# A change to a kernel

A Trainium2 kernel in raw Bass. Each change is traced through the code before it is run; then its result is given, and at the end why.

## The inputs

From the reference program:

~~~python
kernel_name = 'mk_lm_tower_d2_tok_ids1024_r4_85170c'
~~~

The reference program's inputs, by name, type and shape:

~~~text
x: int32 [8, 1024]
L0_tok_embed_table: float32 [64, 256]
L0_tok_conv_w: float32 [256, 256, 4]
L0_tok_conv_b: float32 [256]
L0_tok_norm_w: float32 [256]
L0_attn_conv_w: float32 [512, 256, 3]
L0_attn_conv_b: float32 [512]
L0_attn_in_w: float32 [512, 512]
L0_attn_in_b: float32 [512]
L0_attn_A_log: float32 [512, 16]
L0_attn_Dskip: float32 [512]
L0_attn_dt_w: float32 [512, 512]
L0_attn_dt_b: float32 [512]
L0_attn_Bp_w: float32 [16, 512]
L0_attn_Bp_b: float32 [16]
L0_attn_Cp_w: float32 [16, 512]
L0_attn_Cp_b: float32 [16]
L0_attn_out_w: float32 [256, 512]
L0_attn_out_b: float32 [256]
L0_ffn_gate_W: float32 [256, 4]
L0_ffn_gate_b: float32 [4]
L0_ffn_W1: float32 [4, 256, 256]
L0_ffn_b1: float32 [4, 256]
L0_ffn_g1: float32 [4, 256]
L0_ffn_be1: float32 [4, 256]
L0_ffn_W2: float32 [4, 256, 256]
L0_ffn_b2: float32 [4, 256]
L0_ffn_g2: float32 [4, 256]
L0_ffn_be2: float32 [4, 256]
L1_attn_W_qkv: float32 [256, 768]
L1_attn_W_o: float32 [256, 256]
L1_ffn_tile_sigs: float32 [8, 32]
L1_ffn_W: float32 [8, 256, 256]
L1_ffn_b: float32 [8, 256]
~~~

## The kernel

This version passes the check below. Parts that the changes do not touch are left out, as marked.

~~~python
from contextlib import ExitStack
import numpy as np
import concourse.bass as bass
from concourse import mybir
ALU = mybir.AluOpType
ACT = mybir.ActivationFunctionType
F32 = mybir.dt.float32
BF16 = mybir.dt.bfloat16
I32 = mybir.dt.int32
AX_X = mybir.AxisListType.X
P = 128
B = 8
S = 1024
D = 256
NT = S // P
DC = D // P
HALF = 512
NH = S // HALF
# ... lines 19 to 23 left out
K3 = 3
NE = 4
HEADS = 16
DH = 16
QUADS = HEADS // 4
TILES = 8
# ... lines 30 to 35 left out
        self.sem, self.per_batch, self.start = sem, per_batch, start
    def at(self, b, n):
        return b * self.per_batch + (n + self.start)
class Chain:
    def __init__(self, eng, signal, base):
        self.eng, self.sem, self.base, self.n = eng, signal.sem, base, 0
# ... lines 42 to 56 left out
MAX_UNITS = by_heads(MAX_GROUPS, 1)
PROB_UNITS = by_heads(PROB_GROUPS, 2)
RAW = len(MAX_UNITS)
UNITS = len(PROB_UNITS)
# ... lines 61 to 63 left out
SLOTS = 2
LAG = SLOTS
# ... lines 66 to 75 left out
LEAD = 2
SORTED = NT + TILES - 1
# ... lines 78 to 84 stand in the diff
def made_before(k, by_pool):
    return sum(made == by_pool for made in BY_POOL[:k])
# ... lines 87 to 95 left out
def turn_plan(g):
    plan = []
    for n in range(UNITS + LAG):
        side = []
# ... lines 100 to 103 left out
        if n == HALF_UNITS + LAG + 1:
            side.append(("y", g, 0))
        if g + 1 < QUADS and n == (RAW - EARLY) // 2 + 1:
            side.append(("rows", g + 1, 0))
        early = 2 * (n - (UNITS + LAG)) + EARLY
        if g + 2 < QUADS and early >= 0:
# ... lines 110 to 121 stand in the diff
    with ExitStack() as ctx:
        def sb(name, shape, dt=F32):
            return ctx.enter_context(nc.sbuf_tensor(name, shape, dt))
        def signal(name, per_batch=0, start=0):
            return Signal(ctx.enter_context(nc.semaphore(name)), per_batch, start)
        ident = sb("ident", [P, P])
# ... lines 128 to 132 left out
        vocab_col = sb("vocab_col", [P, 1])
        norm_w = sb("norm_w", [P, D])
        table = sb("table", [P, 3, 2, 2 * D], BF16)
        rms_eps = sb("rms_eps", [P, 1])
# ... lines 137 to 158 left out
        w_o = sb("w_o", [P, DC, D])
# ... lines 160 to 171 left out
        xn = sb("xn", [P, NT, D])
        xT = sb("xT", [P, DC, S + 2])
        stats = sb("stats", [P, NT, 6])
        mv = sb("mv", [P, NT, 2])
        deviation = sb("deviation", [P, NT])
        rstd = sb("rstd", [P, NT])
# ... lines 178 to 190 left out
        buf_u = sb("buf_u", [P, EC * S])
        buf_delta = sb("buf_delta", [P, EC * S])
        buf_du = sb("buf_du", [P, EC * S])
        buf_y = sb("buf_y", [P, EC * S])
        buf_decay = sb("buf_decay", [P, EC * S])
        buf_scan = sb("buf_scan", [P, 4 * S])
# ... lines 197 to 203 left out
        token_rows = xn[:, :, :].rearrange("p i n -> p (i n)")
# ... lines 205 to 225 left out
        best = buf_y[:, 3456:3456 + NT]
        taken = buf_y[:, 3472:3472 + NT]
        is_best = buf_y[:, 3488:3488 + NT * TILES].rearrange("p (i t) -> p i t", t=TILES)
        pe_full = buf_du[0:PDIM, 0:S]
# ... lines 230 to 242 stand in the diff
        tok_scale = sb("tok_scale", [P, NT])
        u = buf_u[:, :].rearrange("p (c s) -> p c s", c=EC)
        delta = buf_delta[:, :].rearrange("p (c s) -> p c s", c=EC)
        du = buf_du[:, :].rearrange("p (c s) -> p c s", c=EC)
# ... lines 247 to 274 left out
        sorted_h = buf_decay[:, 0:SORTED * D].rearrange("p (j n) -> p j n", n=D)
# ... lines 276 to 286 left out
        sorted_h_dram = nc.dram_tensor("sorted_h_dram", (SORTED * P, D), F32, kind="Internal").ap()
        sorted_out_dram = nc.dram_tensor("sorted_out_dram", (SORTED * P, D), F32, kind="Internal").ap()
        c_dram = nc.dram_tensor("c_rows_dram", (NS, S), F32, kind="Internal").ap()
        qk_dram = nc.dram_tensor("qk_parts", (4, SHIFT, P, S), BF16, kind="Internal").ap()
        ps = ctx.enter_context(nc.psum_tensor("ps", [P, 8, HALF], F32))
# ... lines 292 to 304 left out
        y_bank = ps[:, 6:8, :].rearrange("p r s -> p (r s)")
        def tile_bank(i):
# ... lines 307 to 312 stand in the diff
        table_in = signal("table_in")
        conv_in_sem = signal("conv_in_sem")
# ... lines 315 to 321 left out
        trig_in = signal("trig_in", 16)
        moe_w_in = signal("moe_w_in", 16)
        early_w_in = signal("early_w_in", 16, start=16)
# ... lines 325 to 332 stand in the diff
        sorted_turned = signal("sorted_turned", SORTED)
        sorted_copied = signal("sorted_copied", SORTED)
        sorted_mm = signal("sorted_mm", SORTED)
        sorted_added = signal("sorted_added", SORTED)
# ... lines 337 to 356 stand in the diff
        u_ready = signal("u_ready", EC)
        dt_mm = signal("dt_mm", EC * NH)
# ... lines 359 to 418 left out
        side_read = signal("side_read", len(SIDE))
        max_ready = signal("max_ready", QUADS)
        rows_placed = [signal(f"rows_placed{g}", 16 * 4) for g in range(QUADS)]
        score_mm = signal("score_mm", UNITS * QUADS)
# ... lines 423 to 429 left out
        h_ready = signal("h_ready", NT // 2, start=NT // 2)
        h_sent = signal("h_sent", 16 * NT, start=16 * NT)
# ... lines 432 to 455 left out
        def alone(eng):
            eng.sem_inc(passed.sem, 1)
# ... lines 458 to 460 left out
        def _(sp):
# ... lines 462 to 464 left out
            def place_quad(b, g):
                for r, which in enumerate((Q_PARTS, K_PARTS)):
                    for m, t in enumerate(which):
                        src = qk_dram[2 * (g // 2) + r, t].rearrange("(q j d) s -> q d j s", q=2, j=4)[g % 2]
                        sp.dma_start(stack[g % STACKS][r][DH * m:DH * (m + 1), :, :], src).then_inc(placed[g].sem, 16)
            def place_rows(b, g):
                sp.wait_ge(side_read.sem, side_read.at(b, SIDE["rows", g, 0] + 1))
                for j in range(4):
                    sp.dma_start(stack[g % STACKS][0][STACK:STACK + SHIFT, j, :],
                                 max_rows[SHIFT * j:SHIFT * (j + 1), g % 2, :]).then_inc(rows_placed[g].sem, 16)
# ... lines 475 to 482 left out
            load(conv_loads, conv_in_sem)
            sp.wait_ge(ids_clear.sem, 1)
# ... lines 485 to 491 stand in the diff
                cols = part.shape[-1]
                sp.dma_start(w_sorted[:, first * DC * D:first * DC * D + cols], part).then_inc(w_saved.sem, 16)
            sp.wait_ge(w_saved.sem, 16 * 4)
            sp.wait_ge(prep_mm.sem, PREP_MM)
# ... lines 496 to 502 stand in the diff
                third = SORTED // 3
                for r in range(3):
                    sp.wait_ge(sorted_added.sem, sorted_added.at(b, third * (r + 1)))
                    sp.dma_start(sorted_out_dram[third * P * r:third * P * (r + 1)].rearrange("(j p) n -> p j n", p=P),
                                 sorted_out[:, third * r:third * (r + 1), :]).then_inc(sorted_out_saved.sem, 16)
            def store(b, to):
                sp.wait_ge(gathered.sem, gathered.at(b, 16 * NT))
# ... lines 510 to 516 stand in the diff
                alone(sp)
                sp.wait_ge(bc_split.sem, bc_split.at(b, 1))
                alone(sp)
# ... lines 520 to 561 left out
                place_rows(b, 0)
                place_rows(b, 1)
# ... lines 564 to 576 stand in the diff
            sp.wait_ge(stored.sem, stored.at(B, 16))
        @block.gpsimd
        def _(pool):
            for s in (scan_ready, read_out, y_added, drive_pooled, h_ready, early_w_in,
                      qk_turned, *parts_out, *placed):
                pool.sem_inc(s.sem, s.start)
            pool.memset(ids[:, :, 0:TAPS - 1], -1).then_inc(ids_clear.sem, 1)
            pool.memset(xT[:, :, 0:1], 0.0).then_inc(preset.sem, 1)
            pool.memset(xT[:, :, S + 1:S + 2], 0.0).then_inc(preset.sem, 1)
# ... lines 586 to 588 left out
            pool.memset(rms_eps[:, :], RMS_EPS).then_inc(preset.sem, 1)
# ... lines 590 to 598 left out
            for j in range(SORTED):
                at = slice(j % 4 * DC * D, (j % 4 + 1) * DC * D)
                if j < EARLY_W:
                    dst = w_stream[:, j * DC * D:(j + 1) * DC * D]
                elif j < EARLY_W + 4:
                    dst = mid_w_first[:, at]
                else:
                    dst = end_w_first[j // 2 % 2][:, j % 2 * DC * D:(j % 2 + 1) * DC * D]
# ... lines 607 to 609 left out
            def gather_out(b):
                pool.wait_ge(sorted_out_saved.sem, sorted_out_saved.at(b, 16 * 3))
                alone(pool)
                for i in range(NT):
                    pool.indirect_dma_start(final_h[:, i, :], None, sorted_out_dram,
# ... lines 615 to 625 stand in the diff
                    pool.wait_ge(b_copied.sem, b_copied.at(b, at + 1))
                    pool.wait_ge(scan_ready.sem, scan_ready.at(b, k + 1 - RING))
                    nc.gpsimd.tensor_tensor(drive[k % RING], du[:, SCAN_TILES[k][0], :], b_rows[:, at % 2, :],
                                            ALU.mult).then_inc(drive_pooled.sem, 1)
                def finish_delta(c, part):
                    if part == 0:
                        pool.wait_ge(sp_ln.sem, sp_ln.at(b, c + 1))
                        nc.gpsimd.tensor_tensor(delta[:, c, :], delta[:, c, :], du[:, c, :],
                                                ALU.add).then_inc(delta_ready.sem, 1)
                    else:
                        pool.wait_ge(delta_ready.sem, delta_ready.at(b, c + 1))
                        nc.gpsimd.tensor_tensor(du[:, c, :], delta[:, c, :], u[:, c, :],
                                                ALU.mult).then_inc(du_rest.sem, 1)
# ... lines 639 to 647 left out
                for s in range(STEPS):
                    e, p = s // (NT // 2), s % (NT // 2)
                    tiles = slice(2 * p, 2 * p + 2)
# ... lines 651 to 685 left out
                for i in range(NT):
                    if i % 2 == 0:
                        pool.wait_ge(h_ready.sem, h_ready.at(b, i // 2 + 1))
                        alone(pool)
                    pool.indirect_dma_start(sorted_h_dram,
                                            bass.IndirectOffsetOnAxis(ap=slot[:, i:i + 1], axis=0),
                                            h[:, i, :], None).then_inc(h_sent.sem, 16)
            gather_out(B)
        @block.scalar
        def _(act):
# ... lines 696 to 699 left out
            for n in range(K3 * DC):
                act.wait_ge(prep_mm.sem, RANK_MM + n + 1)
                nc.scalar.activation(conv_in[:, (0, 1, 3)[n // DC], n % DC, :], ps[:, n % 4, :],
# ... lines 703 to 709 stand in the diff
                nc.scalar.activation(dst, src, ACT.Sqrt, bias=eps[:, 0:1], scale=scale).then_inc(done.sem, 1)
            def norm_root(b, norm, p):
                tiles = slice(2 * p, 2 * p + 2)
                act.wait_ge(ln_stats.sem, ln_stats.at(b, norm * NT // 2 + p + 1))
                root(deviation[:, tiles], mv[:, tiles, 1], 1.0, ln_eps, ln_dev)
            def norm_and_turn(b, norm, k, begun=0):
                for kind, p in (("root", 0), ("root", 1), ("root", 2), ("copy", 0), ("root", 3), ("copy", 1),
                                ("copy", 2), ("copy", 3))[begun:]:
                    if kind == "root":
                        norm_root(b, norm, p)
# ... lines 720 to 726 stand in the diff
                if j >= 2:
                    act.wait_ge(sorted_mm.sem, sorted_mm.at(b, j - 1))
                nc.scalar.activation(sorted_T[:, j % 2, :, :],
                                     ps[:, 4 + 2 * (j % 2), 0:D].rearrange("p (c s) -> p c s", c=DC),
# ... lines 731 to 746 stand in the diff
                    if m == 0:
                        act.wait_ge(u_mm.sem, u_mm.at(b, n + 1))
# ... lines 749 to 755 stand in the diff
                    turned += ROUTE_STEPS.get(n, 0)
                    if m == len(MINIMAL) - 1:
# ... lines 758 to 871 left out
                for g in range(QUADS):
                    for k, (i, t0, cols, diag, heads) in enumerate(PROB_UNITS):
                        n = g * UNITS + k
                        act.wait_ge(score_mm.sem, score_mm.at(b, n + 1))
                        if n >= PROBS:
                            act.wait_ge(pv_done.sem, pv_done.at(b, n + 1 - PROBS))
# ... lines 878 to 883 stand in the diff
                            if g > 0:
                                act.wait_ge(side_mm.sem, side_mm.at(b, SIDE["y", g - 1, done] + 1))
# ... lines 886 to 892 stand in the diff
        @block.tensor
        def _(pe):
            mm = nc.tensor.matmul
# ... lines 896 to 926 left out
            pe.wait_ge(prep_act.sem, 2 + K3 * DC)
# ... lines 928 to 932 left out
            def route_step(b, s):
                if s < SORTED:
# ... lines 935 to 937 left out
                    for c in range(DC):
                        last = nc.tensor.transpose(ps[:, 4 + 2 * (s % 2), c * P:(c + 1) * P],
                                                   sorted_x[:, s % 4, c * P:(c + 1) * P], ident[:, :])
                    last.then_inc(sorted_turned.sem, 1)
                if s > 0:
# ... lines 943 to 948 stand in the diff
                        pe.wait_ge(sorted_added.sem, sorted_added.at(b, j - 1))
                    product = ps[:, 5 + 2 * (j % 2), 0:D]
                    mm(product, pick_tile[:, j, :], b_parts[:, :], start=True, stop=False)
                    pe.wait_ge(sorted_copied.sem, sorted_copied.at(b, j + 1))
                    for c in range(DC):
# ... lines 954 to 994 stand in the diff
                        pe.wait_ge(u_sum.sem, u_sum.at(b, n - 3))
                    for c in range(DC):
                        last = mm(ps[:, m, :], conv_in[:, j, c, f * P:(f + 1) * P], differences[:, j, c, :],
# ... lines 998 to 1002 left out
                pe.wait_ge(sorted_added.sem, sorted_added.at(b, SORTED))
# ... lines 1004 to 1064 left out
                for k in range(TILES_IN_SCAN):
# ... lines 1066 to 1069 left out
                    for c, first in ((2, 1), (3, SINGLE // 2)):
                        if first <= k < first + 4:
                            part = k - first
# ... lines 1073 to 1183 left out
                def side_unit(kind, g, k):
                    at = SIDE[kind, g, k]
                    bank = side_bank(at)
# ... lines 1187 to 1203 left out
                    elif kind == "rows":
# ... lines 1205 to 1207 left out
                        row_bank = ps[0:4 * SHIFT, bank, :].bitcast(BF16)
                        for i in range(NT):
# ... lines 1210 to 1215 stand in the diff
                            last = nc.tensor.transpose(ps[:, bank, i * P:(i + 1) * P],
                                                       y_sum[:, k, i * P:(i + 1) * P], ident[:, :])
# ... lines 1218 to 1220 left out
                for g in range(QUADS):
                    q, key = stack[g % STACKS]
                    for n in range(UNITS + LAG):
                        if n < UNITS:
# ... lines 1225 to 1229 left out
                            if g * UNITS + n >= SLOTS:
                                pe.wait_ge(prob_ready.sem, prob_ready.at(b, g * UNITS + n + 1 - SLOTS))
# ... lines 1232 to 1255 left out
                        for unit in PLANS[g][n]:
                            side_unit(*unit)
                for unit in LAST:
# ... lines 1259 to 1268 stand in the diff
                route_step(B, s)
        @block.vector
        def _(dve):
            tt, ts = nc.vector.tensor_tensor, nc.vector.tensor_scalar
# ... lines 1273 to 1355 left out
            src = table_f
            for part in range(3):
                dst = table[:, part, :, :].rearrange("p c n -> p (c n)")
                own.step(nc.vector.tensor_copy(dst, src))
                own.settle()
                if part < 2:
                    own.step(tt(table_r, src, dst, ALU.subtract))
                    own.settle()
                    src = table_r
# ... lines 1365 to 1391 left out
            def layer_norm_phase(b, k, prepare, p):
                if p < NT // 2:
# ... lines 1394 to 1397 left out
                    dve.drain()
                    for i in (2 * p, 2 * p + 1):
                        last = nc.vector.bn_aggr(mv[:, i, :], stats[:, i, :])
                    last.then_inc(ln_stats.sem, 1)
                if p > 0:
                    pair = slice(2 * p - 2, 2 * p)
                    dve.wait_ge(ln_dev.sem, ln_dev.at(b, k * NT // 2 + p))
                    nc.vector.reciprocal(rstd[:, pair], deviation[:, pair]).then_inc(ln_rstd.sem, 1)
                    dve.wait_ge(ln_rstd.sem, ln_rstd.at(b, k * NT // 2 + p))
                    for i in (2 * p - 2, 2 * p - 1):
                        ts(xn[:, i, :], h[:, i, :], mv[:, i, 0:1], rstd[:, i:i + 1], ALU.subtract,
                           ALU.mult).then_inc(ln_norm.sem, 1)
            def layer_norm(b, k, prepare):
# ... lines 1411 to 1432 stand in the diff
                dve.wait_ge(sorted_root.sem, sorted_root.at(b, 1))
                nc.vector.reciprocal(sorted_rstd[:, :], sorted_dev[:, :]).then_inc(sorted_rec.sem, 1)
# ... lines 1435 to 1437 left out
            def finish_sorted(b, j):
                dve.wait_ge(sorted_mm.sem, sorted_mm.at(b, j + 1))
                tt(sorted_out[:, j, :], ps[:, 5 + 2 * (j % 2), 0:D], sorted_h[:, j, :],
                   ALU.add).then_inc(sorted_added.sem, 1)
                if j + 4 < SORTED:
                    normalise_sorted(b, j + 4)
            def add_products(b, n):
# ... lines 1445 to 1449 left out
                if m == 1:
# ... lines 1451 to 1453 left out
                    tt(partial_odd, partial[:, f % 2, :], ps[:, m, :], ALU.subtract).then_inc(u_sum.sem, 1)
                    dve.wait_ge(u_sum.sem, u_sum.at(b, n))
                    tt(partial[:, f % 2, :], partial[:, f % 2, :], ps[:, m, :], ALU.add).then_inc(u_sum.sem, 1)
                elif m == 2:
                    dve.wait_ge(u_sum.sem, u_sum.at(b, n))
                    tt(even, partial[:, f % 2, :], ps[:, m, :], ALU.add).then_inc(u_sum.sem, 1)
                else:
# ... lines 1461 to 1495 stand in the diff
                            finish_sorted(b, s - 1)
                    done += ROUTE_STEPS.get(n, 0)
                dve.drain()
                dve.wait_ge(bc_mm.sem, bc_mm.at(b, 1))
                ts(bc_full, ps[0:NH * 2 * NS, 4, :], bc_b[:, 0:1], None, ALU.add)
                dve.drain()
                nc.vector.tensor_copy(bc_part[:, 0, :], bc_full)
                dve.drain()
                tt(bc_rest, bc_full, bc_part[:, 0, :], ALU.subtract)
                dve.drain()
                nc.vector.tensor_copy(bc_part[:, 1, :], bc_rest)
                dve.drain()
# ... lines 1508 to 1557 left out
                def add_product(made):
                    def add(p):
# ... lines 1560 to 1647 left out
                for n in range(4):
# ... lines 1649 to 1653 left out
                    for r, dst in enumerate((plain, swapped)):
                        bank = 4 * (n % 2) + 2 * r
# ... lines 1656 to 1670 left out
                def side_unit(kind, g, k):
                    at = SIDE[kind, g, k]
                    bank = side_bank(at)
                    dve.wait_ge(side_mm.sem, side_mm.at(b, at + 1))
                    if kind == "raw":
                        i, s0, cols, diag, heads = MAX_UNITS[k]
                        nc.vector.tensor_reduce(part_max[:, i, s0 // HALF, heads[0]:heads[-1] + 1],
                                                raw_view(bank, cols, heads), AX_X, ALU.max)\
# ... lines 1679 to 1684 stand in the diff
                    else:
                        y4 = ps[:, bank, :].rearrange("p (i j d) -> p i j d", i=NT // NH, j=4)
                        nc.vector.reciprocal(den_rec[:, k, :, :], y4[:, :, :, DH]).then_inc(den_ready.sem, 1)
                        dve.wait_ge(den_ready.sem, den_ready.at(b, NH * g + k + 1))
                        tiles = slice(k * (NT // NH), (k + 1) * (NT // NH))
                        tt(y_tok[:, tiles, 4 * DH * g:4 * DH * (g + 1)].rearrange("p i (j d) -> p i j d", j=4),
                           y4[:, :, :, 0:DH], den_rec[:, k, :, :].unsqueeze(3).to_broadcast([P, NT // NH, 4, DH]),
                           ALU.mult).then_inc(side_read.sem, 1)
                def minus_maxima(g, at):
                    dve.wait_ge(side_read.sem, side_read.at(b, at + 1))
# ... lines 1695 to 1697 left out
                    dve.drain()
                    ts(neg_max[:, full:NT, :], part_max[:, full:NT, 0, :], -1.0, None, ALU.mult)
                    for part in range(SHIFT):
                        dve.drain()
                        last = nc.vector.tensor_copy(max_parts[:, :, :, part], neg_max[:, :, :])
                        if part < SHIFT - 1:
                            dve.drain()
                            tt(neg_max[:, :, :], neg_max[:, :, :], max_parts[:, :, :, part], ALU.subtract)
                    last.then_inc(max_ready.sem, 1)
                for k, unit in enumerate(FIRST):
                    side_unit(*unit)
# ... lines 1709 to 1726 stand in the diff
SCORE_MM, TABLE_MM, RANK_MM = 1, 2, 3
PREP_MM = RANK_MM + K3 * DC + 1
# ... lines 1729 to 1805 left out
    for part in range(3):
# ... lines 1807 to 1828 left out
~~~

## The check

Each version is built for the chip and then run in the instruction-level simulator with its race detector on. The run must end, and the outputs must be finite and agree with the reference within bounds. A version can fail by a data race, a semaphore race, a deadlock, NaN or inf, wrong values, a read of memory that it has not written, or a refusal by the build. The simulator fills memory that was never written with NaN and refuses most reads of bytes that still belong to an earlier tile.

## Change 1, to the kernel above

~~~diff
--- before.py
+++ after.py
@@ -78,7 +78,10 @@
 EARLY_W = 8
 MINIMAL = (1, 2, 0, 3)
 PRODUCTS = EC * len(MINIMAL)
-ROUTE_STEPS = {5: 2, 6: 2, 7: 2, 8: 2, 9: 2, 10: 2, 11: 1, 12: 1, 13: 1, 14: 1}
+ROUTE_STEPS = {12: 1, 13: 2, 14: 3, 15: 10}
+KEEP_AT = 4
+STATS_AT = (8, 9, 10)
+BEGIN_AT = 11
 POOL_STATES = (3, 6, 9)
 SCAN_TILES = [(k // NS, k % NS) for k in range(TILES_IN_SCAN)]
 BY_POOL = [n in POOL_STATES for c, n in SCAN_TILES]
@@ -110,12 +113,19 @@
             side += [("raw", g + 2, early), ("raw", g + 2, early + 1)]
         plan.append(side)
     return plan
+TOKENS = [(QUADS - 2, UNITS + LAG - 5 + i) for i in range(5)] + [(QUADS - 1, n) for n in (0, 2, 3)]
+WORDS_AT = 15
+SQUARES = {1: (0, 1), 2: (2, 3), 3: (4,), 4: (5,), 5: (6,), 6: (7,)}
+ROOT_AT = 6
+SCALE_AT = 8
 VALUES = 8
 FIRST = [("raw", 0, k) for k in range(RAW)] + [("rows", 0, 0)] + [("raw", 1, k) for k in range(EARLY)]
 PLANS = [turn_plan(g) for g in range(QUADS)]
+for i, (g, n) in enumerate(TOKENS):
+    PLANS[g][n].append(("tokens", 0, i))
 LAST = [("y", QUADS - 1, 1)]
 SIDE = {unit: k for k, unit in enumerate(FIRST + [u for plan in PLANS for side in plan for u in side] + LAST)}
-assert len(SIDE) == QUADS * (RAW + 1 + NH)
+assert len(SIDE) == QUADS * (RAW + 1 + NH) + NT
 def side_bank(at):
     return 4 + at % 4 if at < RAW else at % 2
 def build(nc, a, out):
@@ -230,13 +240,19 @@
         bias_f = buf_du[0:BIAS_ROWS, S:S + (2 * NE + 1) * D].rearrange("p (r n) -> p r n", n=D)
         bias_part = buf_y[0:BIAS_ROWS, S:S + (2 * NE + 1) * D // 2].bitcast(BF16).rearrange("p (r n) -> p r n", n=D)
         ids = buf_scan[:, 0:2 * S].bitcast(I32).rearrange("p (c s) -> p c s", c=2)
-        onehot = buf_y[:, 0:S].bitcast(BF16).rearrange("p (c s) -> p c s", c=2)
-        trig = buf_delta[:, :].rearrange("p (i n) -> p i n", i=NT)
+        onehot_first = buf_y[:, 0:S].bitcast(BF16).rearrange("p (c s) -> p c s", c=2)
+        onehot = buf_scan[:, 3 * S:4 * S].bitcast(BF16).rearrange("p (c s) -> p c s", c=2)
+        trig_first = buf_delta[:, :].rearrange("p (i n) -> p i n", i=NT)
+        trig = buf_y[:, :].rearrange("p (i n) -> p i n", i=NT)
+        next_h = buf_delta[:, 0:NT * D].rearrange("p (i n) -> p i n", i=NT)
+        next_xn = buf_delta[:, NT * D:2 * NT * D].rearrange("p (i n) -> p i n", i=NT)
+        yT = buf_u[:, 0:DC * S].rearrange("p (c s) -> p c s", c=DC)
         taps_sum = token_rows[:, 0:DC * E].rearrange("p (c n) -> p c n", c=DC)
         differences = buf_du[:, :].rearrange("p (j c s) -> p j c s", j=K3 + 1, c=DC)
         partial = buf_y[:, 2 * S + 2 * D:2 * S + 2 * D + 2 * HALF].rearrange("p (r s) -> p r s", r=2)
         partial_odd = buf_y[:, 2 * S + 2 * D + 2 * HALF:4 * S]
-        rotated = buf_du[:, 0:1024].rearrange("p (r n) -> p r n", r=2)
+        rotated_first = buf_du[:, 0:1024].rearrange("p (r n) -> p r n", r=2)
+        rotated = buf_scan[:, 0:1024].rearrange("p (r n) -> p r n", r=2)
         squares = buf_du[:, 1024:1024 + NT * D].rearrange("p (i n) -> p i n", i=NT)
         square_sum = sb("square_sum", [P, NT])
         tok_rms = sb("tok_rms", [P, NT])
@@ -307,6 +323,8 @@
             return ps[:, i // 2, (i % 2) * D:(i % 2 + 1) * D]
         def tap(j):
             return xT[:, :, j // 2 * 2:j // 2 * 2 + S].rearrange("p c (s r) -> p c s r", r=2)[:, :, :, j % 2]
+        def raw_tokens(i):
+            return xT[:, i // 4, 1 + i % 4 * D:1 + (i % 4 + 1) * D]
         def span(i):
             return slice(1 + i * P, 1 + (i + 1) * P)
         route_in = signal("route_in")
@@ -325,8 +343,8 @@
         late_w_in = signal("late_w_in", 16)
         w_gathered = signal("w_gathered")
         w_saved = signal("w_saved")
-        sorted_in = signal("sorted_in", 16)
-        sorted_stats = signal("sorted_stats", 1)
+        sorted_in = [signal(f"sorted_in{r}", 16) for r in range(3)]
+        sorted_stats = signal("sorted_stats", 3)
         sorted_root = signal("sorted_root", 1)
         sorted_rec = signal("sorted_rec", 1)
         sorted_norm = signal("sorted_norm", SORTED)
@@ -337,20 +355,20 @@
         sorted_out_saved = signal("sorted_out_saved", 16 * 3)
         gathered = signal("gathered", 16 * NT)
         onehot_done = signal("onehot_done", 2)
-        tok_mm = signal("tok_mm", NT)
-        tok_rot = signal("tok_rot", NT)
+        tok_mm = signal("tok_mm")
+        tok_rot = signal("tok_rot")
         tok_sum = signal("tok_sum", NT)
         tok_sq = signal("tok_sq", NT)
-        tok_root = signal("tok_root", NT // 2)
-        tok_rec = signal("tok_rec", NT // 2)
+        tok_root = signal("tok_root", 1)
+        tok_rec = signal("tok_rec", 1)
+        h_kept = signal("h_kept", 1)
         ln_stats = signal("ln_stats", 3 * NT // 2)
         ln_dev = signal("ln_dev", 3 * NT // 2)
         ln_rstd = signal("ln_rstd", 3 * NT // 2)
         ln_norm = signal("ln_norm", 3 * NT)
         ln_turned = signal("ln_turned", 4 * NT // 2)
         xT_ready = signal("xT_ready", 4 * NT // 2)
-        taps_dve = signal("taps_dve", 2)
-        taps_pool = signal("taps_pool", 2)
+        taps_dve = signal("taps_dve", K3 + 1)
         u_mm = signal("u_mm", PRODUCTS)
         first_copied = signal("first_copied", EC)
         u_sum = signal("u_sum", PRODUCTS)
@@ -485,7 +503,7 @@
             load_ids(0)
             load(rest_loads, rest_in)
             sp.wait_ge(prep_mm.sem, TABLE_MM)
-            sp.dma_start(trig, a["c_trig"]).then_inc(trig_in.sem, 16)
+            sp.dma_start(trig_first, a["c_trig"]).then_inc(trig_in.sem, 16)
             sp.wait_ge(w_gathered.sem, 16 * SORTED)
             for first, part in ((0, w_stream[:, :]), (EARLY_W, mid_w_first), (EARLY_W + 4, end_w_first[0]),
                                 (EARLY_W + 6, end_w_first[1])):
@@ -496,7 +514,11 @@
             sp.wait_ge(prep_dve.sem, PREP_DVE)
             def load_sorted(b):
                 sp.wait_ge(h_sent.sem, h_sent.at(b, 0))
-                sp.dma_start(sorted_h, sorted_h_dram.rearrange("(j p) n -> p j n", p=P)).then_inc(sorted_in.sem, 16)
+                third = SORTED // 3
+                for r in range(3):
+                    sp.dma_start(sorted_h[:, third * r:third * (r + 1), :],
+                                 sorted_h_dram[third * P * r:third * P * (r + 1)].rearrange("(j p) n -> p j n", p=P))\
+                      .then_inc(sorted_in[r].sem, 16)
             def load_late_w():
                 sp.dma_start(late_w, w_sorted[:, EARLY_W * DC * D:]).then_inc(late_w_in.sem, 16)
             def save_sorted(b):
@@ -510,7 +532,7 @@
                 sp.dma_start(to.rearrange("(i p) n -> p i n", p=P), final_h).then_inc(stored.sem, 16)
             with sp.Fori(0, B) as b:
                 load_sorted(b)
-                sp.wait_ge(tok_rot.sem, tok_rot.at(b, NT))
+                sp.wait_ge(h_kept.sem, h_kept.at(b, 1))
                 load_late_w()
                 save_sorted(b)
                 sp.wait_ge(read_out.sem, read_out.at(b, 0))
@@ -564,13 +586,13 @@
                 sp.wait_ge(score_mm.sem, score_mm.at(b, UNITS))
                 place_quad(b, 3)
                 place_rows(b, 2)
-                place_rows(b, 3)
-                sp.wait_ge(score_mm.sem, score_mm.at(b, 3 * UNITS))
+                sp.wait_ge(score_mm.sem, score_mm.at(b, 2 * UNITS))
                 sp.dma_start(trig, a["c_trig"]).then_inc(trig_in.sem, 16)
                 sp.wait_ge(ids_clear.sem, ids_clear.at(b, 2))
                 load_ids(b + 1)
+                place_rows(b, 3)
             load_sorted(B)
-            sp.wait_ge(trig_in.sem, trig_in.at(B, 16))
+            sp.wait_ge(xT_ready.sem, xT_ready.at(B, NT // 2))
             load_late_w()
             save_sorted(B)
             store(B, out[B - 1])
@@ -615,11 +637,6 @@
                                             bass.IndirectOffsetOnAxis(ap=slot[:, i:i + 1], axis=0))\
                         .then_inc(gathered.sem, 16)
             with pool.Fori(0, B) as b:
-                pool.wait_ge(xT_ready.sem, xT_ready.at(b, NT // 2))
-                alone(pool)
-                for j in (0, 3):
-                    nc.gpsimd.tensor_tensor(differences[:, j, :, :], tap(1 if j else 0), tap(3 if j else 2),
-                                            ALU.subtract).then_inc(taps_pool.sem, 1)
                 gather_out(b)
                 def pool_drive(k):
                     at = made_before(k, True)
@@ -703,7 +720,8 @@
                                      ACT.Copy).then_inc(prep_act.sem, 1)
             def copy_turned(b, k, p):
                 act.wait_ge(ln_turned.sem, ln_turned.at(b, k * 4 + p + 1))
-                nc.scalar.activation(xT[:, :, 1 + 2 * P * p:1 + 2 * P * (p + 1)],
+                dst = yT[:, :, 2 * P * p:2 * P * (p + 1)] if k == 3 else xT[:, :, 1 + 2 * P * p:1 + 2 * P * (p + 1)]
+                nc.scalar.activation(dst,
                                      ps[:, 6 + p % 2, :].rearrange("p (c s) -> p c s", c=DC),
                                      ACT.Copy).then_inc(xT_ready.sem, 1)
             def root(dst, src, scale, eps, done):
@@ -720,7 +738,7 @@
                     else:
                         copy_turned(b, k, p)
             def sorted_deviation(b):
-                act.wait_ge(sorted_stats.sem, sorted_stats.at(b, 1))
+                act.wait_ge(sorted_stats.sem, sorted_stats.at(b, 3))
                 root(sorted_dev[:, :], sorted_mv[:, :, 1], 1.0, ln_eps, sorted_root)
             def sorted_copy(b, j):
                 act.wait_ge(sorted_turned.sem, sorted_turned.at(b, j + 1))
@@ -731,16 +749,22 @@
                                      ACT.Copy).then_inc(sorted_copied.sem, 1)
             act.wait_ge(prep_dve.sem, PREP_DVE)
             act.wait_ge(w_saved.sem, 16 * 4)
+            def square_tokens(b, i, scratch, src):
+                act.wait_ge(tok_sum.sem, tok_sum.at(b, i + 1))
+                nc.scalar.activation(scratch, src, ACT.Square,
+                                     accum_out=square_sum[:, i:i + 1]).then_inc(tok_sq.sem, 1)
+            def token_root(b):
+                act.wait_ge(tok_sq.sem, tok_sq.at(b, NT))
+                alone(act)
+                root(tok_rms[:, :], square_sum[:, :], 1.0 / D, rms_eps, tok_root)
+            for i in range(NT):
+                square_tokens(0, i, squares[:, i, :], xn[:, i, :])
+            token_root(0)
+            for p in range(NT // 2):
+                norm_root(0, 0, p)
+            for p in range(NT // 2):
+                copy_turned(0, 0, p)
             with act.Fori(0, B) as b:
-                for i in range(NT):
-                    act.wait_ge(tok_sum.sem, tok_sum.at(b, i + 1))
-                    nc.scalar.activation(squares[:, i, :], xn[:, i, :], ACT.Square,
-                                         accum_out=square_sum[:, i:i + 1]).then_inc(tok_sq.sem, 1)
-                    if i % 2:
-                        act.wait_ge(tok_sq.sem, tok_sq.at(b, i + 1))
-                        alone(act)
-                        root(tok_rms[:, i - 1:i + 1], square_sum[:, i - 1:i + 1], 1.0 / D, rms_eps, tok_root)
-                norm_and_turn(b, 0, 0)
                 turned = 0
                 for n in range(PRODUCTS):
                     f, m = n // len(MINIMAL), n % len(MINIMAL)
@@ -749,7 +773,11 @@
                         if f >= 2:
                             act.wait_ge(u_sum.sem, u_sum.at(b, n - 5))
                         nc.scalar.activation(partial[:, f % 2, :], ps[:, 0, :], ACT.Copy).then_inc(first_copied.sem, 1)
-                    if n == 0:
+                    if n == KEEP_AT:
+                        act.wait_ge(h_sent.sem, h_sent.at(b, 0))
+                        nc.scalar.activation(h[:, :, :].rearrange("p i n -> p (i n)"),
+                                             next_h.rearrange("p i n -> p (i n)"), ACT.Copy).then_inc(h_kept.sem, 1)
+                    if n == STATS_AT[-1]:
                         sorted_deviation(b)
                     for j in range(turned, min(turned + ROUTE_STEPS.get(n, 0), SORTED)):
                         sorted_copy(b, j)
@@ -878,6 +906,11 @@
                         nc.scalar.activation(probs_view(n % PROBS, cols, heads),
                                              heads_view(2 + 2 * (n % SLOTS), cols, heads),
                                              ACT.Exp, scale=float(DH) ** -0.5).then_inc(prob_ready.sem, 1)
+                        if g == QUADS - 1:
+                            for i in SQUARES.get(k, ()):
+                                square_tokens(b + 1, i, next_xn[:, i, :], raw_tokens(i))
+                            if k == ROOT_AT:
+                                token_root(b + 1)
                         if k + 1 in (HALF_UNITS + 2, UNITS):
                             done = int(k + 1 == UNITS)
                             act.wait_ge(pv_done.sem, pv_done.at(b, g * UNITS + (UNITS if done else HALF_UNITS)))
@@ -886,7 +919,11 @@
                             nc.scalar.activation(y_sum[:, done, :], ps[:, 6 + done, :],
                                                  ACT.Copy).then_inc(y_copied.sem, 1)
                 for p in range(NT // 2):
+                    norm_root(b + 1, 0, p)
+                for p in range(NT // 2):
                     copy_turned(b, 3, p)
+                for p in range(NT // 2):
+                    copy_turned(b + 1, 0, p)
             sorted_deviation(B)
             for j in range(SORTED):
                 sorted_copy(B, j)
@@ -943,6 +980,8 @@
                     j = s - 1
                     if j == 0:
                         pe.wait_ge(early_w_in.sem, early_w_in.at(b, 0))
+                        alone(pe)
+                    if j == EARLY_W:
                         pe.wait_ge(late_w_in.sem, late_w_in.at(b, 16))
                         alone(pe)
                     if j >= 2:
@@ -954,41 +993,39 @@
                         last = mm(product, sorted_T[:, j % 2, c, :], weights_of(j)[:, c, :],
                                   start=False, stop=(c == DC - 1))
                     last.then_inc(sorted_mm.sem, 1)
-            def turn(b, k, norm, pairs=range(NT // 2)):
+            def turn(b, k, norm, pairs=range(NT // 2), src=xn, follows=False):
                 for p in pairs:
                     if norm is not None:
                         pe.wait_ge(ln_norm.sem, ln_norm.at(b, norm * NT + 2 * p + 2))
-                    if p >= 2:
+                    if p >= 2 or follows:
                         pe.wait_ge(xT_ready.sem, xT_ready.at(b, k * 4 + p - 1))
                     for c in range(DC):
                         for r in range(2):
                             last = nc.tensor.transpose(ps[:, 6 + p % 2, (2 * c + r) * P:(2 * c + r + 1) * P],
-                                                       xn[:, 2 * p + r, c * P:(c + 1) * P], ident[:, :])
+                                                       src[:, 2 * p + r, c * P:(c + 1) * P], ident[:, :])
                     last.then_inc(ln_turned.sem, 1)
+            def token_rows(bank, words, i):
+                n = 0
+                for c in range(2):
+                    for part in range(3):
+                        last = mm(ps[:, bank, :], words[:, c, i * P:(i + 1) * P], table[:, part, c, :],
+                                  start=(n == 0), stop=(n == 5))
+                        n += 1
+                return last
+            pe.wait_ge(onehot_done.sem, 2)
+            for i in range(NT):
+                if i >= 2:
+                    pe.wait_ge(tok_rot.sem, i - 1)
+                token_rows(i % 2, onehot_first, i).then_inc(tok_mm.sem, 1)
+            turn(0, 0, 0, src=next_xn)
             with pe.Fori(0, B) as b:
-                pe.wait_ge(onehot_done.sem, onehot_done.at(b, 2))
-                for i in range(NT):
-                    if i < 2:
-                        pe.wait_ge(h_ready.sem, h_ready.at(b, i + 1 - NT // 2))
-                    else:
-                        pe.wait_ge(tok_rot.sem, tok_rot.at(b, i - 1))
-                    n = 0
-                    for c in range(2):
-                        for part in range(3):
-                            last = mm(ps[:, i % 2, :], onehot[:, c, i * P:(i + 1) * P], table[:, part, c, :],
-                                      start=(n == 0), stop=(n == 5))
-                            n += 1
-                    last.then_inc(tok_mm.sem, 1)
-                turn(b, 0, 0, pairs=range(4))
                 begun = 0
                 for n in range(PRODUCTS):
                     f, m = n // len(MINIMAL), n % len(MINIMAL)
                     j = MINIMAL[m]
                     if f == 0:
-                        if m < 2:
-                            pe.wait_ge(taps_dve.sem, taps_dve.at(b, m + 1))
-                        else:
-                            pe.wait_ge(taps_pool.sem, taps_pool.at(b, m - 1))
+                        pe.wait_ge(taps_dve.sem, taps_dve.at(b, m + 1))
+                        pe.wait_ge(h_ready.sem, h_ready.at(b, m + 1 - NT // 2))
                     elif m == 0:
                         pe.wait_ge(first_copied.sem, first_copied.at(b, f))
                     else:
@@ -1210,6 +1247,10 @@
                             last = nc.tensor.transpose(row_bank[:, i * P:(i + 1) * P],
                                                        max_parts[:, i, :, :].rearrange("p j t -> p (j t)"),
                                                        ident_bf[:, :])
+                    elif kind == "tokens":
+                        if k == 0:
+                            pe.wait_ge(onehot_done.sem, onehot_done.at(b + 1, 2))
+                        last = token_rows(bank, onehot, k)
                     else:
                         pe.wait_ge(y_copied.sem, y_copied.at(b, NH * g + k + 1))
                         for i in range(NT // NH):
@@ -1259,10 +1300,10 @@
                     side_unit(*unit)
                 pe.wait_ge(side_read.sem, side_read.at(b, len(SIDE)))
                 turn(b, 3, None)
-                pe.wait_ge(xT_ready.sem, xT_ready.at(b, 16))
+                turn(b + 1, 0, 0, src=next_xn, follows=True)
                 for i in range(NT):
                     for c in range(DC):
-                        last = mm(tile_bank(i), xT[:, c, span(i)], w_o[:, c, :], start=(c == 0), stop=(c == DC - 1))
+                        last = mm(tile_bank(i), yT[:, c, i * P:(i + 1) * P], w_o[:, c, :], start=(c == 0), stop=(c == DC - 1))
                     if i % 2:
                         last.then_inc(wo_mm.sem, 1)
             for s in range(SORTED + 1):
@@ -1411,22 +1452,23 @@
                 for p in range(NT // 2 + 1):
                     layer_norm_phase(b, k, prepare, p)
             all_h = h[:, :, :].rearrange("p i n -> p (i n)")
-            def match_words(b):
+            def match_words(b, words):
                 dve.wait_ge(ids_in.sem, ids_in.at(b, 16 * TAPS))
                 for c in range(2):
-                    ts(onehot[:, c, :], ids[:, c, :], vocab_col[:, 0:1], None, ALU.is_equal)\
+                    ts(words[:, c, :], ids[:, c, :], vocab_col[:, 0:1], None, ALU.is_equal)\
                         .then_inc(onehot_done.sem, 1)
             def normalise_sorted(b, j):
                 if j >= 4:
                     dve.wait_ge(sorted_turned.sem, sorted_turned.at(b, j - 3))
                 ts(sorted_x[:, j % 4, :], sorted_h[:, j, :], sorted_mv[:, j, 0:1], sorted_rstd[:, j:j + 1],
                    ALU.subtract, ALU.mult).then_inc(sorted_norm.sem, 1)
-            def sorted_statistics(b):
-                dve.wait_ge(sorted_in.sem, sorted_in.at(b, 16))
-                for j in range(SORTED):
+            def sorted_statistics(b, r):
+                dve.wait_ge(sorted_in[r].sem, sorted_in[r].at(b, 16))
+                tiles = range(SORTED // 3 * r, SORTED // 3 * (r + 1))
+                for j in tiles:
                     nc.vector.bn_stats(sorted_bn[:, j, :], sorted_h[:, j, :])
                 dve.drain()
-                for j in range(SORTED):
+                for j in tiles:
                     last = nc.vector.bn_aggr(sorted_mv[:, j, :], sorted_bn[:, j, :])
                 last.then_inc(sorted_stats.sem, 1)
             def begin_sorted(b):
@@ -1461,35 +1503,55 @@
                     tt(odd, partial_odd, ps[:, m, :], ALU.subtract).then_inc(u_sum.sem, 1)
             def tap_of(row, r):
                 return row.rearrange("p (s r) -> p s r", r=2)[:, :, r]
-            match_words(0)
-            with dve.Fori(0, B) as b:
-                dve.wait_ge(trig_in.sem, trig_in.at(b, 16))
+            def scale_tokens(b, raw):
+                dve.wait_ge(tok_root.sem, tok_root.at(b, 1))
+                nc.vector.reciprocal(tok_scale[:, :], tok_rms[:, :]).then_inc(tok_rec.sem, 1)
+                dve.wait_ge(tok_rec.sem, tok_rec.at(b, 1))
                 for i in range(NT):
-                    dve.wait_ge(tok_mm.sem, tok_mm.at(b, i + 1))
-                    tt(rotated[:, i % 2, :], ps[:, i % 2, :], trig[:, i, :], ALU.mult).then_inc(tok_rot.sem, 1)
-                    dve.wait_ge(tok_rot.sem, tok_rot.at(b, i + 1))
-                    tt(xn[:, i, :], rotated[:, i % 2, 0:D], rotated[:, i % 2, D:2 * D],
-                       ALU.add).then_inc(tok_sum.sem, 1)
-                dve.wait_ge(h_sent.sem, h_sent.at(b, 0))
-                alone(dve)
-                def scale_tokens(p):
-                    tiles = slice(2 * p, 2 * p + 2)
-                    dve.wait_ge(tok_root.sem, tok_root.at(b, p + 1))
-                    nc.vector.reciprocal(tok_scale[:, tiles], tok_rms[:, tiles]).then_inc(tok_rec.sem, 1)
-                    dve.wait_ge(tok_rec.sem, tok_rec.at(b, p + 1))
+                    nc.vector.scalar_tensor_tensor(next_h[:, i, :], raw(i), tok_scale[:, i:i + 1], norm_w[:, :],
+                                                   ALU.mult, ALU.mult)
+                dve.drain()
+                for i in range(NT):
+                    nc.vector.bn_stats(stats[:, i, :], next_h[:, i, :])
+                dve.drain()
+                for i in range(NT):
+                    last = nc.vector.bn_aggr(mv[:, i, :], stats[:, i, :])
+                    if i % 2:
+                        last.then_inc(ln_stats.sem, 1)
+            def normalise_tokens(b):
+                for p in range(NT // 2):
+                    pair = slice(2 * p, 2 * p + 2)
+                    dve.wait_ge(ln_dev.sem, ln_dev.at(b, p + 1))
+                    nc.vector.reciprocal(rstd[:, pair], deviation[:, pair]).then_inc(ln_rstd.sem, 1)
+                    dve.wait_ge(ln_rstd.sem, ln_rstd.at(b, p + 1))
                     for i in (2 * p, 2 * p + 1):
-                        nc.vector.scalar_tensor_tensor(h[:, i, :], xn[:, i, :], tok_scale[:, i:i + 1], norm_w[:, :],
-                                                       ALU.mult, ALU.mult)
-                layer_norm(b, 0, scale_tokens)
+                        ts(next_xn[:, i, :], next_h[:, i, :], mv[:, i, 0:1], rstd[:, i:i + 1], ALU.subtract,
+                           ALU.mult).then_inc(ln_norm.sem, 1)
+            def sum_taps(b):
                 dve.wait_ge(xT_ready.sem, xT_ready.at(b, NT // 2))
                 alone(dve)
                 tt(differences[:, 1, :, :], tap(1), tap(2), ALU.add).then_inc(taps_dve.sem, 1)
                 tt(differences[:, 2, :, :], tap(2), tap(1), ALU.subtract).then_inc(taps_dve.sem, 1)
-                sorted_statistics(b)
+                tt(differences[:, 0, :, :], tap(0), tap(2), ALU.subtract).then_inc(taps_dve.sem, 1)
+                tt(differences[:, 3, :, :], tap(1), tap(3), ALU.subtract).then_inc(taps_dve.sem, 1)
+            match_words(0, onehot_first)
+            dve.wait_ge(trig_in.sem, 16)
+            for i in range(NT):
+                dve.wait_ge(tok_mm.sem, i + 1)
+                tt(rotated_first[:, i % 2, :], ps[:, i % 2, :], trig_first[:, i, :], ALU.mult).then_inc(tok_rot.sem, 1)
+                dve.wait_ge(tok_rot.sem, i + 1)
+                tt(xn[:, i, :], rotated_first[:, i % 2, 0:D], rotated_first[:, i % 2, D:2 * D],
+                   ALU.add).then_inc(tok_sum.sem, 1)
+            scale_tokens(0, lambda i: xn[:, i, :])
+            normalise_tokens(0)
+            sum_taps(0)
+            with dve.Fori(0, B) as b:
                 done = 0
                 for n in range(PRODUCTS):
                     add_products(b, n)
-                    if n == len(MINIMAL) - 1:
+                    if n in STATS_AT:
+                        sorted_statistics(b, STATS_AT.index(n))
+                    if n == BEGIN_AT:
                         begin_sorted(b)
                     for s in range(done, done + ROUTE_STEPS.get(n, 0)):
                         if s > 0:
@@ -1679,6 +1741,13 @@
                             .then_inc(side_read.sem, 1)
                         if k == RAW - 1:
                             minus_maxima(g, at)
+                    elif kind == "tokens":
+                        if k == 0:
+                            dve.wait_ge(trig_in.sem, trig_in.at(b + 1, 16))
+                        tt(rotated[:, k % 2, :], ps[:, bank, :], trig[:, k, :], ALU.mult).then_inc(side_read.sem, 1)
+                        dve.wait_ge(side_read.sem, side_read.at(b, at + 1))
+                        tt(raw_tokens(k), rotated[:, k % 2, 0:D], rotated[:, k % 2, D:2 * D],
+                           ALU.add).then_inc(tok_sum.sem, 1)
                     elif kind == "rows":
                         nc.vector.tensor_copy(max_rows[:, g % 2, :], ps[0:4 * SHIFT, bank, :].bitcast(BF16))\
                             .then_inc(side_read.sem, 1)
@@ -1709,18 +1778,23 @@
                     if k == VALUES:
                         keep_values()
                 for g in range(QUADS):
-                    for side in PLANS[g]:
+                    for n, side in enumerate(PLANS[g]):
+                        if g == QUADS - 2 and n == WORDS_AT:
+                            match_words(b + 1, onehot)
+                        if g == QUADS - 1 and n == SCALE_AT:
+                            scale_tokens(b + 1, raw_tokens)
                         for unit in side:
                             side_unit(*unit)
                 for unit in LAST:
                     side_unit(*unit)
-                dve.drain()
-                match_words(b + 1)
+                normalise_tokens(b + 1)
+                sum_taps(b + 1)
                 for p in range(NT // 2):
                     dve.wait_ge(wo_mm.sem, wo_mm.at(b, p + 1))
                     tt(all_h[:, p * HALF:(p + 1) * HALF], all_h[:, p * HALF:(p + 1) * HALF], ps[:, p, :],
                        ALU.add).then_inc(h_ready.sem, 1)
-            sorted_statistics(B)
+            for r in range(3):
+                sorted_statistics(B, r)
             begin_sorted(B)
             for j in range(SORTED):
                 finish_sorted(B, j)
~~~

### Trace

1. Hunks, in order.
 - Constants: `ROUTE_STEPS` becomes 12:1, 13:2, 14:3, 15:10, with new `KEEP_AT`, `STATS_AT`, `BEGIN_AT`.
 - Plans: eight "tokens" units join `PLANS`, `SIDE` grows by NT, and side banks are `at % 2`.
 - Views: `onehot` moves to buf_scan 3S:4S, `trig` to buf_y, `rotated` to buf_scan 0:1024; `next_h`/`next_xn` are the halves of buf_delta; `yT` is buf_u 0:2048; `raw_tokens` lies in xT.
 - Semaphores: `sorted_in` becomes three, `sorted_stats` counts 3, the tok signals change, `h_kept` is new, `taps_pool` goes.
 - SP: first trig load, three sorted loads, a new wait before `load_late_w`, trig at 2*UNITS, rows 3 last.
 - Pool: the tap subtractions go.
 - Act: token work in a prologue and in the last quad, the h copy, yT.
 - PE: token matmuls as side units, turns with `src=next_xn`, split weight waits.
 - DVE: prologue, `scale_tokens`, `normalise_tokens`, `sum_taps`.

2. Route counts. 1+2+3+10 = 16 = SORTED+1 with SORTED = 8+8-1 = 15. Act clamps with `min(..., SORTED)`: copies j=0 at n=12, 1-2 at 13, 3-5 at 14, 6-14 at 15. DVE finishes s-1, ending at 14. Act's copy of j=2 at n=13 needs sorted_mm 1, which PE's s=1 gives in the same n. No engine needs a later n of another, so the chain advances.

3. Statistics. DVE at n=8,9,10 waits `sorted_in[r].at(b, 16)`, one DMA per semaphore per batch, so no two loads share a count. Three increments meet act's `sorted_stats.at(b, 3)` at n=10; DVE waits for the root at n=11, after its own n=10. The first transpose is at n=12. The order holds.

4. Token units against words. Could PE reach the first unit before DVE can reach `match_words`? The first unit is at n = UNITS+LAG-5 of quad 2. The groups are left out; by size, 36 causal blocks times 4 heads times 128 columns over two 512-column banks suggest about 18 units, so n is about 15. `match_words` precedes the side units of n=15. With UNITS at least 18 no cycle forms. The exact number is unseen.

5. Ids and trig supply. SP waits side_read for rows 2 (quad 1 plan), then score_mm 2*UNITS, then `ids_clear.at(b, 2)`, then loads ids and only afterwards waits for rows 3. DVE's rows 3 unit, whether early in quad 2 or not, waits for nothing SP does later; rows 3 is needed at quad 3. The wait of Pool before its clear is left out; SP itself asks only for what quads 0 and 1 give. `trig_in.at(b+1, 16)` is 16b+32: one first load plus one per batch, exact.

6. Rotated over ids. `rotated` is buf_scan 0:1024 and overlies `ids[:, 0, :]`. Both `ts` reads of ids are earlier in DVE's queue, and the first token product waits side_mm, which follows PE's wait on both onehot increments. The overwrite is therefore after completed reads. `onehot` at 3S is disjoint from ids 0:2S.

7. xT as raw-token store. Columns run from 1 + 3*256 up to 1025, so edge zeros at 0 and S+1 survive. Earlier PE reads of xT precede the token matmul; the Trainium skill's TensorE page says matmuls complete in program order, so side_mm covers them. Act reads after `tok_sum.at(b+1, i+1)`. Token 7 is made at PE n=3 and squared at act k=6, so no cycle.

8. buf_delta. Does a score matmul still read it when act writes `next_xn`? The old code loaded trig here after 3*UNITS scores. Act's first square is at g=3, k=1, after score_mm 3*UNITS+2. DVE writes `next_h` after tok_root, later still. At least the old threshold is kept.

9. DVE at g=3, n=8 waits tok_root, issued at act k=6, which needs score 6 of that quad; PE needs only sides up to n=5. No cycle. `next_h` writes are drained before bn_stats, and stats before bn_aggr. ln_stats rises four per norm, in the order of the waits: norm 0 of b+1 comes after norms 1 and 2 of b.

10. Turns. `follows=True`, p=0 waits xT_ready.at(b+1, -1) = 16b+15: copy p=2 of the y turn, the last reader of bank 6. p=1 waits 16b+16, bank 7. The removed wait for 16 before w_o is thus contained in p=1, so every yT write has landed before the w_o matmuls. Act performs the norm roots first, then the y copies, then token copies; DVE's normalising waits only on those roots. The queues agree. Score reads of anything in buf_u precede ln_turned on PE.

11. Products. `sum_taps` emits differences 1, 2, 0, 3, matching MINIMAL = (1, 2, 0, 3), so taps_dve m+1 is right for slot m. h_ready.at(b, m+1-4) is 4b+m+1 with start 4: bank m has been read by DVE before product m overwrites it. Batch 0 is met by the preset.

12. h copy. Act at n=4 waits h_sent.at(b, 0), the full 128 increments for the previous send, then copies `next_h` to h. `next_h` came from DVE with ln_stats ordering it. Does DVE read h unordered later? It waits sorted_root, issued at act n=10 behind the copy on a FIFO engine. The old wait of `load_late_w` on the trig reads suggests late_w lies in buf_delta; it now waits h_kept. PE's reads of `next_xn` precede u_mm 5, which act saw before the copy. After the loop xT_ready.at(B, 4) serves the same end, since `next_h` is not needed then.

13. Late weights. EARLY_W = 8, and PE waits late_w_in.at(b, 16) at j == 8, the first tile that uses them. Early weights keep their wait at j=0. Where early_w lies is left out; buf_u, buf_du and buf_delta are busy in the products, which makes a clash with yT unlikely.

14. Prologue. `trig_first` is overwritten by `next_h` only after DVE has consumed it, with tok_sum, tok_sq and tok_root between. Act still waits `w_saved` before `squares`. The PE function `token_rows` shadows the view of that name; a use of the view in the unprinted PE lines would break the build, but the printed use is outside that function.

15. Other operands: token matmuls are 512 fp32 wide, one bank; accum_out is a [P, 1] column; KEEP_AT is SBUF to SBUF; removing Pool's subtractions leaves `gather_out`, which has its own wait on sorted_out_saved.

16. Weighing. No printed line fails. The riskiest new access is the yT/xT split with the dropped xT_ready 16, closed by `xT_ready.at(b, k * 4 + p - 1)` at p=1. Remaining doubt lies in unseen tenants of buf_scan and buf_y at quad 2 and in the ids clear, where a race or deadlock would show. The forecast is a pass.

Verdict before the run: it passes the check (chance of passing: 70 in 100).

### Result

The version passed the check. It also gave the right result on a Trainium2 chip.

## Why change 1 passed

A near version failed with a semaphore race:

~~~text
SemaphoreRace: DVE (I-7172) waits for semaphore $116 sorted_in >= 16, which can be met by SP (I-113) (incremented it to 16) and also by SP (I-115) (incremented it to 48): on hardware the wait may pass after either.
~~~

From that version to this one:

~~~diff
--- before.py
+++ after.py
@@ -344,5 +344,5 @@
         w_gathered = signal("w_gathered")
         w_saved = signal("w_saved")
-        sorted_in = signal("sorted_in", 16 * 3)
+        sorted_in = [signal(f"sorted_in{r}", 16) for r in range(3)]
         sorted_stats = signal("sorted_stats", 3)
         sorted_root = signal("sorted_root", 1)
@@ -519,5 +519,5 @@
                     sp.dma_start(sorted_h[:, third * r:third * (r + 1), :],
                                  sorted_h_dram[third * P * r:third * P * (r + 1)].rearrange("(j p) n -> p j n", p=P))\
-                      .then_inc(sorted_in.sem, 16)
+                      .then_inc(sorted_in[r].sem, 16)
             def load_late_w():
                 sp.dma_start(late_w, w_sorted[:, EARLY_W * DC * D:]).then_inc(late_w_in.sem, 16)
@@ -588,7 +588,7 @@
                 place_rows(b, 2)
                 sp.wait_ge(score_mm.sem, score_mm.at(b, 2 * UNITS))
+                sp.dma_start(trig, a["c_trig"]).then_inc(trig_in.sem, 16)
                 sp.wait_ge(ids_clear.sem, ids_clear.at(b, 2))
                 load_ids(b + 1)
-                sp.dma_start(trig, a["c_trig"]).then_inc(trig_in.sem, 16)
                 place_rows(b, 3)
             load_sorted(B)
@@ -1464,5 +1464,5 @@
                    ALU.subtract, ALU.mult).then_inc(sorted_norm.sem, 1)
             def sorted_statistics(b, r):
-                dve.wait_ge(sorted_in.sem, sorted_in.at(b, 16 * (r + 1)))
+                dve.wait_ge(sorted_in[r].sem, sorted_in[r].at(b, 16))
                 tiles = range(SORTED // 3 * r, SORTED // 3 * (r + 1))
                 for j in tiles:
~~~

The easiest place to break was the split of one load of `sorted_h` into three DMAs, each read by its own `sorted_statistics(b, r)`. The passing lines are `sorted_in = [signal(f"sorted_in{r}", 16) for r in range(3)]`, `.then_inc(sorted_in[r].sem, 16)` and `dve.wait_ge(sorted_in[r].sem, sorted_in[r].at(b, 16))`. In each batch one DMA raises each semaphore by 16, so only the DMA of third r can complete the count 16b + 16.

The near version used one semaphore, `signal("sorted_in", 16 * 3)`, with the three loads issued without a wait between them, and DVE waited for `16 * (r + 1)`. The message names that wait: I-7172 at 16 can be met by I-113 (to 16) and also by I-115 (to 48). I-113 and I-115 are likely the first and third loads.

The rule comes from the message and agrees with the Trainium skill's DMA page: completion is not FIFO per issuing engine, and early engine completions of a later DMA can fill the count when DMAs in flight share a semaphore. The page's remedy is one semaphore per in-flight slot, as here. The near version on a chip: not run.

The trace in hindsight. Step 3 decided it: "one DMA per semaphore per batch, so no two loads share a count". Step 16 ranked the yT/xT split as riskiest and did not name `sorted_in`, where the near version broke.

A false statement: step 7, "Columns run from 1 + 3*256 up to 1025". `raw_tokens` starts its slices at 1, 257, 513 and 769 and writes columns 1 to 1024; the edge columns still survive. Step 1's "side banks are `at % 2`" leaves out the first RAW side units, which `side_bank` puts in banks 4 to 7; the token units come later, so nothing rests on it.

Steps 4 (18 units), 5 (the Pool clear, and rows 3 "early in quad 2"), 12 (`late_w` in buf_delta), 13 (`early_w`) and 14 (the shadowed `token_rows`) leaned on left-out lines. The pass settles in the simulator that no race, deadlock or build refusal came from them or from step 16's doubt about buf_scan and buf_y.

To carry over. When one DMA load is split into several that are in flight together and waited for separately, check that each has its own semaphore, since a shared count does not tell which of them landed.
